# A change to a kernel

A Trainium2 kernel in raw Bass for eight cores. Each change is traced through the code before it is run; then its result is given, and at the end why.

## The inputs

From the reference program:

~~~python
kernel_name = 'mk_seq_preln_d1_jaxref_1024_02a35d'
def setup_inputs(seed: int = 0):
    np.random.seed(seed)
    _w = jnp.asarray
    def _L0_attn_setup():
        import jax, jax.numpy as jnp
        import numpy as np
        import math
        D_KEY = 64
        D_VALUE = 64
        NUM_HEADS = 16
        D_MODEL = D_VALUE * NUM_HEADS
        key = jax.random.key(seed)
        ks = jax.random.split(key, 5)
        B, N = (2, 2048)
        s = 1.0 / math.sqrt(D_MODEL)
        return {'x': jax.random.normal(ks[0], (B, N, D_MODEL), dtype=jnp.float32), 'Wq': jax.random.normal(ks[1], (D_MODEL, D_KEY * NUM_HEADS), dtype=jnp.float32) * s, 'Wk': jax.random.normal(ks[2], (D_MODEL, D_KEY * NUM_HEADS), dtype=jnp.float32) * s, 'Wv': jax.random.normal(ks[3], (D_MODEL, D_MODEL), dtype=jnp.float32) * s, 'Wp': jax.random.normal(ks[4], (D_MODEL, D_MODEL), dtype=jnp.float32) * s}
    _L0_attn_in = _L0_attn_setup()
    def _L0_ffn_setup():
        import jax, jax.numpy as jnp
        import numpy as np
        D_MODEL = 1024
        key = jax.random.key(seed)
        k_x, k_w, k_a1, k_a2 = jax.random.split(key, 4)
        x = jax.random.normal(k_x, (4, 2048, D_MODEL), dtype=jnp.float32)
        weight = jax.random.normal(k_w, (D_MODEL, D_MODEL), dtype=jnp.float32) * 0.02
        aux_weight1 = jax.random.normal(k_a1, (D_MODEL, D_MODEL), dtype=jnp.float32) * 0.02
        aux_weight2 = jax.random.normal(k_a2, (D_MODEL, D_MODEL), dtype=jnp.float32) * 0.02
        bias = jnp.zeros((D_MODEL,), dtype=jnp.float32)
        return {'x': x, 'weight': weight, 'aux_weight1': aux_weight1, 'aux_weight2': aux_weight2, 'bias': bias}
    _L0_ffn_in = _L0_ffn_setup()
    _d = {
        "L0_attn_x": _L0_attn_in["x"],
        "L0_attn_Wq": _L0_attn_in["Wq"],
        "L0_attn_Wk": _L0_attn_in["Wk"],
        "L0_attn_Wv": _L0_attn_in["Wv"],
        "L0_attn_Wp": _L0_attn_in["Wp"],
        "L0_ffn_weight": _L0_ffn_in["weight"],
        "L0_ffn_aux_weight1": _L0_ffn_in["aux_weight1"],
        "L0_ffn_aux_weight2": _L0_ffn_in["aux_weight2"],
        "L0_ffn_bias": _L0_ffn_in["bias"],
    }
    _x0 = _d["L0_attn_x"]
    _d["L0_attn_x"] = jax.random.normal(jax.random.fold_in(jax.random.key(seed), 1), (8, 2048, 1024), dtype=_x0.dtype)
    del _x0
    return _d
~~~

## The kernel

This version passes the check below.

~~~python
import contextlib
from collections import deque
import numpy as np
import ml_dtypes
import concourse.bass as bass
import concourse.mybir as mybir
from concourse.bass_utils import run_bass_kernel_spmd
F32 = mybir.dt.float32
BF16 = mybir.dt.bfloat16
AF = mybir.ActivationFunctionType
ALU = mybir.AluOpType
AX = mybir.AxisListType
N = 2048
D = 1024
NT = N // 128
NK = D // 128
NP = 8
EPS = 1e-5
VW = 96
PW = 66
TA = 4 * PW
GA = TA + 128
QC = 256
NSLOT = 3
BATCH = 2
NPB = 4
NXN = 4
NCQ = N // QC
MPI = 1024 // (2 * QC)
NU = NT // MPI
NQT = QC // 128
NPV = (NQT + 1) // 2
NFILL = 8 - 2 * NSLOT - NPV
class Sem:
    def __init__(self, handle, step):
        self.h = handle
        self.step = step
        self.n = 0
    def inc(self, instr):
        instr.then_inc(self.h, self.step)
        self.n += self.step
        return (self, self.n)
def build_program():
    nc = bass.Bass("TRN2", target_bir_lowering=False)
    x_d = nc.dram_tensor("x", [N, D], F32, kind="ExternalInput").ap()
    wqkv_d = nc.dram_tensor("wqkv", [3, NP, 128, NK * 128], F32, kind="ExternalInput").ap()
    big_d = {}
    for wn in ("w1t", "w2", "w3", "wp"):
        big_d[wn] = nc.dram_tensor(wn, [128, NK * D], F32, kind="ExternalInput").ap()
    bias_d = nc.dram_tensor("bias", [1, D], F32, kind="ExternalInput").ap()
    identb_d = nc.dram_tensor("identb", [128, 128], BF16, kind="ExternalInput").ap()
    identf_d = nc.dram_tensor("identf", [128, 128], F32, kind="ExternalInput").ap()
    out_d = nc.dram_tensor("out", [N, D], F32, kind="ExternalOutput").ap()
    ctx = contextlib.ExitStack()
    E = ctx.enter_context
    with ctx:
        def sb(name, cols, dt):
            return E(nc.sbuf_tensor(name, [128, cols], dt))
        S = sb("S", NK * N, BF16)
        aoT = sb("aoT", NP * N, BF16)
        qT = [sb(f"qT{i}", N, BF16) for i in range(2)]
        kT = [sb(f"kT{i}", N, BF16) for i in range(2)]
        v = [sb(f"v{i}", NT * 2 * VW, BF16) for i in range(2)]
        P = [sb(f"P{i}", 1024, BF16) for i in range(NPB)]
        wsl = [[sb(f"w{n}{i}", NK * 128, BF16) for i in range(2)] for n in "qkv"]
        bufA = sb("bufA", NK * D, BF16)
        bufB = sb("bufB", NK * D, BF16)
        bufC = sb("bufC", NK * D, BF16)
        xs = sb("xs", 6 * D, F32)
        xn = [sb(f"xn{i}", D, BF16) for i in range(NXN)]
        ao = [sb(f"ao{i}", QC, BF16) for i in range(2)]
        sq = [sb(f"sq{i}", N, BF16) for i in range(2)]
        identb = sb("identb_sb", 128, BF16)
        identf = sb("identf_sb", 128, F32)
        onesb = sb("onesb", 1, BF16)
        sixteenth = sb("sixteenth", 128, F32)
        biasb = sb("biasb", D, F32)
        mhalf = sb("mhalf", 1, F32)
        st6 = [sb(f"st6_{i}", 12, F32) for i in range(4)]
        mv = sb("mv", 2 * NT, F32)
        ve = sb("ve", NT, F32)
        rs = sb("rs", NT, F32)
        rs1 = sb("rs1", NT, F32)
        nm = sb("nm", NT, F32)
        ngm = sb("ngm", NT, F32)
        mv2 = sb("mv2", 2 * NT, F32)
        ve2 = sb("ve2", NT, F32)
        rs2 = sb("rs2", NT, F32)
        nm2 = sb("nm2", NT, F32)
        gm = sb("gm", 2, F32)
        g2 = sb("g2", 1, F32)
        cb = [sb(f"cb{i}", 1, F32) for i in range(2)]
        rc = [sb(f"rc{i}", 2 * NQT, F32) for i in range(2)]
        S_k = S[:].rearrange("p (k n) -> p k n", k=NK)
        ao_k = aoT[:].rearrange("p (k n) -> p k n", k=NP)
        A_k = bufA[:].rearrange("p (k n) -> p k n", k=NK)
        B_k = bufB[:].rearrange("p (k n) -> p k n", k=NK)
        A_h = bufA[:].rearrange("p (h k n) -> p h k n", h=2, k=NK)
        B_e = bufB[:].rearrange("p (e k n) -> p e k n", e=NK, k=NK)
        C_k = bufC[:].rearrange("p (k n) -> p k n", k=NK)
        wsl_k = [[w[:].rearrange("p (k n) -> p k n", k=NK) for w in ws] for ws in wsl]
        v_h = [t[:].rearrange("p (g c) -> p g c", c=VW) for t in v]
        aoT_f = aoT[:].bitcast(F32)
        bufC_f = bufC[:].bitcast(F32)
        x_tile = [aoT_f[:, D * t:D * (t + 1)] for t in range(8)]
        x_tile += [xs[:, D * t:D * (t + 1)] for t in range(6)]
        x_tile += [bufC_f[:, D * t:D * (t + 1)] for t in range(2)]
        S_f = S[:].bitcast(F32)
        xn2T = [S[:, 1024 * i:1024 * (i + 1)].rearrange("p (k n) -> p k n", k=NK) for i in range(3)]
        th = [S_f[:, 2048 + 1024 * i:2048 + 1024 * (i + 1)] for i in range(3)]
        sc = [E(nc.psum_tensor(f"sc{i}", [128, 1024], F32)) for i in range(NSLOT)]
        pv = [E(nc.psum_tensor(f"pv{i}", [128, 512], F32)) for i in range(NPV)]
        fl = [E(nc.psum_tensor(f"fl{i}", [128, 512], F32)) for i in range(NFILL)]
        bank = []
        for t in sc:
            bank += [t[:, 0:512], t[:, 512:1024]]
        PV0 = len(bank)
        bank += [t[:] for t in pv]
        FL0 = len(bank)
        bank += [t[:] for t in fl]
        bank_b = [b.bitcast(BF16) for b in bank]
        bank_free = [None] * 8
        TE, VE, SE, SP, GP = nc.tensor, nc.vector, nc.scalar, nc.sync, nc.gpsimd
        def esem(name):
            return Sem(E(nc.semaphore(name)), 1)
        def dsem(name):
            return Sem(E(nc.semaphore(name)), 16)
        s_te, s_ve, s_se, s_gp = esem("s_te"), esem("s_ve"), esem("s_se"), esem("s_gp")
        d_c = dsem("d_c")
        d_b = dsem("d_b")
        d_x = [dsem(f"d_x{t}") for t in range(NT)]
        d_w = [[dsem(f"d_w{n}{i}") for i in range(2)] for n in "qkv"]
        d_A = [dsem(f"d_A{i}") for i in range(4)]
        d_B = [dsem(f"d_B{i}") for i in range(4)]
        d_C = [dsem(f"d_C{i}") for i in range(4)]
        d_o = [dsem(f"d_o{i}") for i in range(3)]
        waited = {}
        def need(eng, *tokens):
            for tok in tokens:
                if tok is None:
                    continue
                sem, n = tok
                if waited.get((eng, sem), 0) < n:
                    eng.wait_ge(sem.h, n)
                    waited[(eng, sem)] = n
        for t in range(NT):
            x_rows = x_d[128 * t:128 * (t + 1), :]
            d_x[t].inc(SP.dma_start(x_tile[t], x_rows))
        x_in = [(d_x[t], 16) for t in range(NT)]
        d_c.inc(SE.dma_start(identb[:], identb_d))
        const_in = d_c.inc(SE.dma_start(identf[:], identf_d))
        def load_slice(n, p):
            return d_w[n][p % 2].inc(GP.dma_start(wsl[n][p % 2][:], wqkv_d[n, p]))
        w_in = {}
        half_in = s_gp.inc(GP.memset(mhalf[:], -0.5))
        need(SE, half_in)
        s_se.inc(SE.activation(nm2[:, 0:1], mhalf[:, 0:1], AF.Identity))
        GP.memset(sixteenth[:], -1.0 / 16.0)
        GP.memset(onesb[:], 1.0)
        for i in range(2):
            gp_ones = s_gp.inc(GP.memset(v[i][:], 1.0))
        def load_quarter(dst, sems, wn, i, after):
            need(GP, *after)
            return sems[i].inc(GP.dma_start(dst[:, 2048 * i:2048 * (i + 1)], big_d[wn][:, 2048 * i:2048 * (i + 1)]))
        quarters = deque()
        ring = {"banks": list(range(8)), "i": 0}
        def next_bank():
            b = ring["banks"][ring["i"] % len(ring["banks"])]
            ring["i"] += 1
            need(TE, bank_free[b])
            return b
        S_in = [[] for _ in range(4)]
        k_in, q_in, v_in = {}, {}, {}
        proj_mm = {}
        sq_in = {}
        g_mm = {}
        def proj_mms(n, p, g, b):
            need(TE, w_in[(n, p)], *S_in[g])
            for k in range(NK):
                ins = TE.matmul(bank[b], wsl_k[n][p % 2][:, k, :], S_k[:, k, 512 * g:512 * (g + 1)],
                                start=(k == 0), stop=(k == NK - 1))
                if k < NK - 1:
                    yield 1
            proj_mm[(n, p)] = s_te.inc(ins)
        def evict_qk(n, p, g, b, eng, sem):
            dst = (qT, kT)[n][p % 2][:, 512 * g:512 * (g + 1)]
            need(eng, proj_mm[(n, p)], qk_done.get(p - 2))
            (q_in, k_in)[n][(p, g)] = bank_free[b] = sem.inc(
                SE.copy(dst, bank[b]) if eng is SE else VE.tensor_copy(dst, bank[b]))
        def square(n, p, g):
            src = (qT, kT)[n][p % 2][:, 512 * g:512 * (g + 1)]
            need(VE, (q_in, k_in)[n][(p, g)], g_mm.get((n, p - 1)))
            sq_in[(n, p, g)] = s_ve.inc(VE.tensor_mul(sq[n][:, 512 * g:512 * (g + 1)], src, src))
        soon = []
        def unit_k(p, g):
            b = next_bank()
            yield from proj_mms(1, p, g, b)
            evict_qk(1, p, g, b, VE, s_ve)
            soon.append(lambda: square(1, p, g))
        def unit_q(p, g):
            b = next_bank()
            yield from proj_mms(0, p, g, b)
            evict_qk(0, p, g, b, VE, s_ve)
            soon.append(lambda: square(0, p, g))
        def v_mms(p, g, b):
            need(TE, w_in[(2, p)], *S_in[g])
            for j in range(4):
                t = 4 * g + j
                for k in range(NK):
                    ins = TE.matmul(bank[b][:, 128 * j:128 * (j + 1)], S_k[:, k, 128 * t:128 * (t + 1)],
                                    wsl_k[2][p % 2][:, k, :], start=(k == 0), stop=(k == NK - 1),
                                    skip_group_check=True)
                    if (j, k) != (3, NK - 1):
                        yield 0.25
            proj_mm[(2, p)] = s_te.inc(ins)
        def evict_v(p, g, b, eng, sem):
            dst = v_h[p % 2][:, 8 * g:8 * (g + 1), 0:64]
            src = bank[b].rearrange("p (g c) -> p g c", c=64)
            need(eng, proj_mm[(2, p)], pv_done.get(p - 2), gp_ones)
            v_in[(p, g)] = bank_free[b] = sem.inc(
                SE.copy(dst, src) if eng is SE else VE.tensor_copy(dst, src))
        def unit_v(p, g):
            b = next_bank()
            yield from v_mms(p, g, b)
            evict_v(p, g, b, VE, s_ve)
        def run(unit):
            for _ in unit:
                pass
        g_in = {}
        cb_in = {}
        def guard1(p, b, own):
            for n in range(2):
                need(TE, gp_ones, bank_free[b], *[sq_in[(n, p, g)] for g in range(4)])
                for t in range(NT):
                    ins = TE.matmul(bank[b][:, GA + NT * n + t:GA + NT * n + t + 1],
                                    sq[n][:, 128 * t:128 * (t + 1)],
                                    onesb[:], start=own, stop=True, skip_group_check=True)
                g_mm[(n, p)] = s_te.inc(ins)
            def evict():
                need(VE, g_mm[(1, p)], g_in.get("gm_read"))
                g_in["gm"] = bank_free[b] = s_ve.inc(VE.tensor_reduce(
                    gm[:], bank[b][:, GA:GA + 2 * NT].rearrange("p (n t) -> p n t", n=2), AX.X, ALU.max))
            return evict
        def guard2(p, b, own):
            need(TE, g_in["gm"], const_in, bank_free[b])
            mm = g_in["gm_read"] = s_te.inc(TE.matmul(bank[b][0:2, TA:TA + 128], gm[:], identf[:],
                                                      start=own, stop=True, skip_group_check=True))
            def evict():
                need(VE, mm, g_in.get("g2_read"))
                m = g_in["g2"] = s_ve.inc(VE.reduce_max(g2[0:2, :], bank[b][0:2, TA:TA + 128], axis=AX.X))
                if not own:
                    need(VE, m)
                    m = s_ve.inc(VE.memset(bank[b][:, TA:TA + 128], 0.0))
                bank_free[b] = m
            return evict
        def guard3(p, b, own):
            need(TE, g_in["g2"], gp_ones, bank_free[b])
            mm = g_in["g2_read"] = s_te.inc(TE.matmul(bank[b][:, GA:GA + 1], sixteenth[0:2, :], g2[0:2, :],
                                                      start=own, stop=True, skip_group_check=True))
            def evict():
                need(VE, mm, exp_done.get(p - 2))
                cb_in[p] = bank_free[b] = s_ve.inc(VE.tensor_copy(cb[p % 2][:], bank[b][:, GA:GA + 1]))
            return evict
        fold = {"w12": [], "w123": {}}
        def unit_w12(e, ch):
            b = next_bank()
            assert A_in[(ch, 3)] and B_in[e | 1]
            for k in range(NK):
                need(TE, A_in[(ch, k // 2)], B_in[e | 1])
                ins = TE.matmul(bank[b], B_e[:, e, k, :], A_h[:, ch, k, :], start=(k == 0), stop=(k == NK - 1))
                if k < NK - 1:
                    yield 1
            fold["w12_mm"] = s_te.inc(ins)
            need(VE, fold["w12_mm"])
            fold["w12_in"] = bank_free[b] = s_ve.inc(
                VE.tensor_copy(C_k[:, e, 512 * ch:512 * (ch + 1)], bank[b]))
            if (e, ch) == (0, 0):
                for i in range(4):
                    quarters.append(lambda t, i=i: load_half_quarter(1, i, [fold["w12_mm"], t]))
            if (e, ch) == (NK - 1, 1):
                fold["w3_in"] = []
                for i in range(4):
                    quarters.append(lambda t, i=i: fold["w3_in"].append(
                        load_quarter(bufA, d_A, "w3", i, [fold["w12_mm"], t])))
        def unit_w123(ct, fh):
            b = next_bank()
            need(TE, fold["w12_in"])
            for k in range(NK):
                need(TE, fold["w3_in"][k // 2])
                ins = TE.matmul(bank[b], C_k[:, k, 128 * ct:128 * (ct + 1)],
                                A_k[:, k, 512 * fh:512 * (fh + 1)], start=(k == 0), stop=(k == NK - 1))
                if k < NK - 1:
                    yield 1
            fold["w123_mm"] = s_te.inc(ins)
            need(VE, fold["w123_mm"], fold["w12_mm"])
            fold["w123_in"] = bank_free[b] = s_ve.inc(
                VE.tensor_copy(B_k[:, ct, 512 * fh:512 * (fh + 1)], bank[b]))
            if (ct, fh) == (NK - 1, 1):
                fold["wp_in"] = []
                for i in range(4):
                    quarters.append(lambda t, i=i: fold["wp_in"].append(
                        load_quarter(bufC, d_C, "wp", i, [fold["w123_mm"], t])))
        qk_mm, exp_in, pv_mm = {}, {}, {}
        qk_done, exp_done, pv_done = {}, {}, {}
        norm_in, ao_mm, aoT_in = {}, {}, {}
        iters = [(p, c, u) for p in range(NP) for c in range(NCQ) for u in range(NU)]
        def emit_qk(t):
            p, c, u = iters[t]
            s = t % NSLOT
            need(TE, bank_free[2 * s], bank_free[2 * s + 1])
            need(TE, q_in[(p, (QC * c) // 512)])
            for i in range(MPI):
                m = MPI * u + i
                need(TE, k_in[(p, m // 4)])
                for h in range(2):
                    ins = TE.matmul(sc[s][:, 512 * h + QC * i:512 * h + QC * (i + 1)],
                                    kT[p % 2][64 * h:64 * (h + 1), 128 * m:128 * (m + 1)],
                                    qT[p % 2][64 * h:64 * (h + 1), QC * c:QC * (c + 1)],
                                    start=True, stop=True, tile_position=(64 * h, 0),
                                    skip_group_check=True)
            qk_mm[t] = s_te.inc(ins)
            qk_done[p] = qk_mm[t]
        def emit_exp(t):
            p, c, u = iters[t]
            s = t % NSLOT
            need(SE, qk_mm[t], cb_in[p], pv_mm.get(t - NPB))
            exp_in[t] = s_se.inc(SE.activation(P[t % NPB][:], sc[s][:], AF.Exp,
                                               bias=cb[p % 2][:], scale=0.125))
            bank_free[2 * s] = bank_free[2 * s + 1] = exp_done[p] = exp_in[t]
        def emit_pv(t):
            p, c, u = iters[t]
            need(TE, exp_in[t], bank_free[PV0])
            for i in range(MPI):
                m = MPI * u + i
                need(TE, v_in[(p, m // 4)])
                for qt in range(NQT):
                    for h in range(2):
                        col = PW * (qt * 2 + h)
                        off = 512 * h + QC * i + 128 * qt
                        ins = TE.matmul(bank[PV0][:, col:col + 65],
                                        P[t % NPB][:, off:off + 128],
                                        v[p % 2][:, VW * (2 * m + h):VW * (2 * m + h) + 65],
                                        start=(u == 0 and i == 0 and qt == 0 and h == 0),
                                        stop=(u == NU - 1 and i == MPI - 1), skip_group_check=True)
            pv_mm[t] = s_te.inc(ins)
            pv_done[p] = pv_mm[t]
        def emit_norm(p, c):
            i = (p * NCQ + c) % 2
            nb = 2 * NQT
            need(VE, pv_done[p], norm_in.get((p * NCQ + c) - 2))
            sums = bank[PV0][:, 0:PW * nb].rearrange("p (g c) -> p g c", c=PW)
            m = s_ve.inc(VE.reciprocal(rc[i][:], sums[:, :, 64]))
            need(VE, m, ao_mm.get((p * NCQ + c) - 2))
            norm_in[p * NCQ + c] = bank_free[PV0] = s_ve.inc(VE.tensor_tensor(
                ao[i][:].rearrange("p (g c) -> p g c", c=64), sums[:, :, 0:64],
                rc[i][:].unsqueeze(2).to_broadcast([128, nb, 64]), ALU.mult))
        def turn_half(p, c, qt):
            i = (p * NCQ + c) % 2
            area = bank[PV0][:, TA:TA + 128]
            need(TE, norm_in[p * NCQ + c], const_in, bank_free[PV0])
            mm = ao_mm[p * NCQ + c] = s_te.inc(TE.matmul(area, ao[i][:, 128 * qt:128 * (qt + 1)], identb[:],
                                                         start=False, stop=True, skip_group_check=True))
            need(VE, mm)
            m = aoT_in[(p, c)] = s_ve.inc(VE.tensor_copy(
                ao_k[:, p, QC * c + 128 * qt:QC * c + 128 * (qt + 1)], area))
            if qt < NQT - 1:
                need(VE, m)
                m = s_ve.inc(VE.memset(area, 0.0))
            bank_free[PV0] = m
        def turn_last(p, c, b):
            i = (p * NCQ + c) % 2
            need(TE, norm_in[p * NCQ + c], const_in)
            for qt in range(NQT):
                ins = TE.transpose(bank_b[b][:, 128 * qt:128 * (qt + 1)],
                                   ao[i][:, 128 * qt:128 * (qt + 1)], identb[:])
            mm = ao_mm[p * NCQ + c] = s_te.inc(ins)
            need(VE, mm)
            aoT_in[(p, c)] = bank_free[b] = s_ve.inc(
                VE.tensor_copy(ao_k[:, p, QC * c:QC * (c + 1)], bank_b[b][:, 0:QC]))
        xr = {}
        x1_in, add_done, x2_in, xn2_in, t2_mm, xn2T_in, ff_mm, tanh_in, th_in, out_in = ({} for _ in range(10))
        xn_read = {}
        wp_add = {}
        stage = {"tail": False}
        late = []
        norm_later = []
        def scalar_soon(thunk):
            if stage["tail"]:
                thunk()
            else:
                late.append(thunk)
        def reload(t):
            need(SP, add_done.get(t - 6), xn_in[8 + t % 6])
            xr[t] = d_x[t].inc(SP.dma_start(xs[:, D * (t % 6):D * (t % 6 + 1)], x_d[128 * t:128 * (t + 1), :]))
        def x1_tile(t):
            return xs[:, D * (t % 6):D * (t % 6 + 1)]
        def emit_base(t):
            need(GP, xr[t], rs1_in)
            x1_in[t] = s_gp.inc(GP.tensor_scalar(x1_tile(t), x1_tile(t), rs1[:, t:t + 1], nm[:, t:t + 1],
                                                 ALU.mult, ALU.add))
        early = {}
        def wp_mms(t, fh, b, ks):
            for k in ks:
                ins = TE.matmul(bank[b], ao_k[:, k, 128 * t:128 * (t + 1)],
                                C_k[:, k, 512 * fh:512 * (fh + 1)], start=(k == ks[0]), stop=(k == ks[-1]))
                if k != ks[-1]:
                    yield 1
            mm = s_te.inc(ins)
            need(VE, mm, x1_in[t], early.get((t, fh)))
            xh = x1_tile(t)[:, 512 * fh:512 * (fh + 1)]
            wp_add[(t, fh)] = bank_free[b] = s_ve.inc(VE.tensor_add(xh, xh, bank[b]))
        def unit_wp_early(t, fh):
            b = next_bank()
            need(TE, *fold["wp_in"], aoT_in[(NP - 2, (128 * t) // QC)])
            yield from wp_mms(t, fh, b, range(NP - 1))
            early[(t, fh)] = wp_add[(t, fh)]
        def unit_wp(t, fh):
            b = next_bank()
            need(TE, *fold["wp_in"], aoT_in[(NP - 1, (128 * t) // QC)])
            yield from wp_mms(t, fh, b, range(NP - 1, NP) if (t, fh) in early else range(NP))
            if stage["tail"]:
                x1_stats(t, fh)
            else:
                soon.append(lambda: x1_stats(t, fh))
        def x1_stats(t, fh):
            need(VE, wp_add[(t, fh)])
            st = st6[t % 4]
            m = s_ve.inc(VE.bn_stats(st[:, 6 * fh:6 * (fh + 1)], x1_tile(t)[:, 512 * fh:512 * (fh + 1)]))
            if fh == 1:
                need(VE, m)
                m = s_ve.inc(VE.bn_aggr(mv2[:, 2 * t:2 * t + 2], st[:]))
                need(VE, m)
                m = s_ve.inc(VE.tensor_scalar(ve2[:, t:t + 1], mv2[:, 2 * t + 1:2 * t + 2], EPS, None, ALU.add))
                need(GP, m, gp_ones)
                m = s_gp.inc(GP.tensor_tensor(rs2[:, t:t + 1], ve2[:, t:t + 1], mhalf[:, 0:1], ALU.pow))
                need(GP, m)
                m = s_gp.inc(GP.tensor_scalar(nm2[:, t:t + 1], mv2[:, 2 * t:2 * t + 1], rs2[:, t:t + 1],
                                              -1.0, ALU.mult, ALU.mult))
                def normalise():
                    if stage["tail"]:
                        need(SE, m, xn_read.get(t - NXN), wp_add[(t, 1)])
                        xn2_in[t] = s_se.inc(SE.activation(xn[t % NXN][:], x1_tile(t), AF.Identity,
                                                           bias=nm2[:, t:t + 1], scale=rs2[:, t:t + 1]))
                    else:
                        need(GP, m, xn_read.get(t - NXN), wp_add[(t, 1)])
                        xn2_in[t] = s_gp.inc(GP.tensor_scalar(xn[t % NXN][:], x1_tile(t), rs2[:, t:t + 1],
                                                              nm2[:, t:t + 1], ALU.mult, ALU.add))
                if stage["tail"]:
                    norm_later.append(normalise)
                else:
                    normalise()
        def unit_t2(t):
            b = next_bank()
            need(TE, xn2_in[t])
            for k in range(NK):
                ins = TE.transpose(bank_b[b][:, 128 * k:128 * (k + 1)], xn[t % NXN][:, 128 * k:128 * (k + 1)],
                                   identb[:])
                if k < NK - 1:
                    yield 0.25
            xn_read[t] = s_te.inc(ins)
            eng, sem = (SE, s_se) if stage["tail"] else (VE, s_ve)
            need(eng, xn_read[t], ff_mm.get(t - 3), proj_mm[(0, NP - 1)], proj_mm[(1, NP - 1)],
                 proj_mm[(2, NP - 1)])
            dst, src = S[:, 1024 * (t % 3):1024 * (t % 3 + 1)], bank_b[b][:, 0:1024]
            xn2T_in[t] = bank_free[b] = sem.inc(SE.copy(dst, src) if stage["tail"] else VE.tensor_copy(dst, src))
        def last_tile():
            t = NT - 1
            sums = []
            def add_and_store(h, c0, w, m):
                need(VE, m)
                m = s_ve.inc(VE.tensor_add(h, h, x1_tile(t)[:, c0:c0 + w]))
                need(SP, m)
                d_o[t % 3].inc(SP.dma_start(out_d[128 * t:128 * (t + 1), c0:c0 + w], h))
            for c0, w in ((0, 512), (512, 256), (768, 256)):
                b = next_bank()
                need(TE, fold["w123_in"], xn2T_in[t])
                for k in range(NK):
                    ins = TE.matmul(bank[b][:, 0:w], xn2T[t % 3][:, k, :], B_k[:, k, c0:c0 + w],
                                    start=(k == 0), stop=(k == NK - 1))
                ff_mm[t] = s_te.inc(ins)
                need(VE, ff_mm[t], out_in.get(t - 3), bias_in)
                h = th[t % 3][:, c0:c0 + w]
                m = bank_free[b] = s_ve.inc(VE.tensor_add(h, bank[b][:, 0:w], biasb[:, c0:c0 + w]))
                need(SE, m)
                m = s_se.inc(SE.activation(h, h, AF.Tanh))
                sums.append((h, c0, w, m))
                if c0 == 768:
                    for args in sums:
                        add_and_store(*args)
            return
            yield
        def unit_ff(t, fh):
            b = next_bank()
            need(TE, fold["w123_in"], xn2T_in[t])
            for k in range(NK):
                ins = TE.matmul(bank[b], xn2T[t % 3][:, k, :], B_k[:, k, 512 * fh:512 * (fh + 1)],
                                start=(k == 0), stop=(k == NK - 1))
                if k < NK - 1:
                    yield 1
            ff_mm[t] = s_te.inc(ins)
            need(VE, ff_mm[t], out_in.get(t - 3), bias_in)
            h = th[t % 3][:, 512 * fh:512 * (fh + 1)]
            m0 = bank_free[b] = s_ve.inc(VE.tensor_add(h, bank[b], biasb[:, 512 * fh:512 * (fh + 1)]))
            def rest():
                need(SE, m0)
                m = s_se.inc(SE.activation(h, h, AF.Tanh))
                need(GP, m, wp_add[(t, fh)])
                add_done[t] = s_gp.inc(GP.tensor_add(h, h, x1_tile(t)[:, 512 * fh:512 * (fh + 1)]))
                if fh == 1:
                    need(SP, add_done[t])
                    out_in[t] = d_o[t % 3].inc(SP.dma_start(out_d[128 * t:128 * (t + 1), :], th[t % 3]))
                    if t + 6 < NT:
                        reload(t + 6)
            scalar_soon(rest)
        t1_mm = {}
        xn_in = {}
        xn1 = [xn[i] if i < NXN else P[i - NXN] for i in range(2 * NXN)]
        def ln1_tile(t):
            need(VE, x_in[t])
            st = st6[t % 4]
            for h in range(2):
                m = s_ve.inc(VE.bn_stats(st[:, 6 * h:6 * (h + 1)], x_tile[t][:, 512 * h:512 * (h + 1)]))
            need(VE, m)
            m = s_ve.inc(VE.bn_aggr(mv[:, 2 * t:2 * t + 2], st[:]))
            need(VE, m)
            s_ve.inc(VE.tensor_scalar(ngm[:, t:t + 1], mv[:, 2 * t:2 * t + 1], -1.0, None, ALU.mult))
            m = s_ve.inc(VE.tensor_scalar(ve[:, t:t + 1], mv[:, 2 * t + 1:2 * t + 2], EPS, None, ALU.add))
            need(GP, m, gp_ones)
            m = s_gp.inc(GP.tensor_tensor(rs[:, t:t + 1], ve[:, t:t + 1], mhalf[:, 0:1], ALU.pow))
            if t % 4 == 0:
                need(GP, m)
                nm_in[t] = s_gp.inc(GP.tensor_tensor(nm[:, t:t + 1], ngm[:, t:t + 1], rs[:, t:t + 1], ALU.mult))
                return
            eng, sem = (VE, s_ve) if t == NT - 1 else (GP, s_gp)
            need(eng, m, t1_mm.get(t - 2 * NXN))
            xn_in[t] = sem.inc(eng.tensor_scalar(xn1[t % (2 * NXN)][:], x_tile[t], ngm[:, t:t + 1],
                                                 rs[:, t:t + 1], ALU.add, ALU.mult))
        nm_in = {}
        def ln1_se(t):
            need(SE, nm_in[t], t1_mm.get(t - 2 * NXN))
            xn_in[t] = s_se.inc(SE.activation(xn1[t % (2 * NXN)][:], x_tile[t], AF.Identity,
                                              bias=nm[:, t:t + 1], scale=rs[:, t:t + 1]))
        def ln1_turn(t, eng, sem):
            b = next_bank()
            need(TE, xn_in[t], const_in)
            for k in range(NK):
                ins = TE.transpose(bank_b[b][:, 128 * k:128 * (k + 1)],
                                   xn1[t % (2 * NXN)][:, 128 * k:128 * (k + 1)], identb[:])
            t1_mm[t] = s_te.inc(ins)
            need(eng, t1_mm[t])
            dst = S_k[:, :, 128 * t:128 * (t + 1)]
            src = bank_b[b][:, 0:1024].rearrange("p (k n) -> p k n", k=NK)
            bank_free[b] = sem.inc(SE.copy(dst, src) if eng is SE else VE.tensor_copy(dst, src))
            S_in[t // 4].append(bank_free[b])
        def first_proj(n, p, g):
            b = next_bank()
            run(v_mms(p, g, b) if n == 2 else proj_mms(n, p, g, b))
            return b
        need(TE, const_in)
        for _ in range(20):
            TE.matmul(bank[7][:, 0:128], identb[:], identb[:], start=True, stop=True)
        need(GP, x_in[0])
        w_in[(1, 0)] = load_slice(1, 0)
        for t in range(4):
            ln1_tile(t)
            if t == 0:
                ln1_se(0)
            if t == 1:
                w_in[(0, 0)] = load_slice(0, 0)
            ln1_turn(t, SE, s_se)
            for _ in range((8, 12, 14, 8)[t]):
                TE.matmul(bank[7][:, 0:128], identb[:], identb[:], start=True, stop=True)
        w_in[(2, 0)] = load_slice(2, 0)
        for g in range(NT // 4 - 1):
            t0 = 4 * g + 4
            ln1_tile(t0)
            ln1_tile(t0 + 1)
            ln1_se(t0)
            bk = first_proj(1, 0, g)
            bq = first_proj(0, 0, g)
            evict_qk(1, 0, g, bk, SE, s_se)
            ln1_turn(t0, SE, s_se)
            evict_qk(0, 0, g, bq, SE, s_se)
            ln1_turn(t0 + 1, SE, s_se)
            ln1_tile(t0 + 2)
            ln1_tile(t0 + 3)
            if g == 0:
                w_in[(1, 1)] = load_slice(1, 1)
                ln1_turn(6, SE, s_se)
                ln1_turn(7, SE, s_se)
                evict_v(0, 0, first_proj(2, 0, 0), SE, s_se)
            elif g == 1:
                bv = first_proj(2, 0, 1)
                ln1_turn(10, SE, s_se)
                evict_v(0, 1, bv, SE, s_se)
                ln1_turn(11, SE, s_se)
                evict_qk(1, 1, 0, first_proj(1, 1, 0), SE, s_se)
            else:
                for h in range(3):
                    square(1, 0, h)
                    square(0, 0, h)
                ln1_turn(14, SE, s_se)
                bv = first_proj(2, 0, 2)
                ln1_turn(15, VE, s_ve)
                evict_v(0, 2, bv, SE, s_se)
                evict_qk(1, 1, 1, first_proj(1, 1, 1), SE, s_se)
        b = first_proj(1, 0, 3)
        evict_qk(1, 0, 3, b, VE, s_ve)
        square(1, 0, 3)
        b = first_proj(0, 0, 3)
        evict_qk(0, 0, 3, b, SE, s_se)
        square(0, 0, 3)
        evict_qk(1, 1, 2, first_proj(1, 1, 2), SE, s_se)
        ring["banks"] = [7, 4, 5, 6]
        ring["i"] = 0
        b = next_bank()
        values = v_mms(0, 3, b)
        for _ in range(8):
            next(values)
        guard1(0, next_bank(), True)()
        for t in range(BATCH):
            emit_qk(t)
        guard2(0, next_bank(), True)()
        for _ in range(8):
            next(values)
        guard3(0, next_bank(), True)()
        run(values)
        evict_v(0, 3, b, VE, s_ve)
        for g in range(3):
            square(1, 1, g)
        need(GP, x_in[NT - 1])
        for n in (0, 2):
            w_in[(n, 1)] = load_slice(n, 1)
        A_in, B_in = {}, {}
        def load_half_quarter(ch, i, after):
            need(GP, *after)
            c0 = 4096 * ch + 1024 * i
            A_in[(ch, i)] = d_A[i].inc(GP.dma_start(bufA[:, c0:c0 + 1024], big_d["w1t"][:, c0:c0 + 1024]))
        def load_columns(e, after):
            need(GP, *after)
            B_in[e] = d_B[e // 2].inc(GP.dma_start(bufB[:, 1024 * e:1024 * (e + 1)],
                                                   big_d["w2"][:, 1024 * e:1024 * (e + 1)]))
        for i in range(4):
            quarters.append(lambda t, i=i: load_half_quarter(0, i, [t]))
        for e in range(NK):
            quarters.append(lambda t, e=e: load_columns(e, [t]))
        need(VE, xn_in[NT - 4], xn_in[NT - 2])
        s_ve.inc(VE.tensor_mul(nm[:], ngm[:], rs[:]))
        rs1_in = s_ve.inc(VE.tensor_scalar(rs1[:], rs[:], 1.0, None, ALU.add))
        ring["banks"] = [FL0]
        units = deque()
        cur = []
        def advance(cost):
            while not cur and units:
                unit = units.popleft()
                c = next(unit, None)
                if c is not None:
                    cur.append(unit)
                    cost -= c
            while cur and cost > 0:
                c = next(cur[0], None)
                if c is None:
                    cur.pop()
                else:
                    cost -= c
        def finish():
            if cur:
                run(cur.pop())
        folds = deque()
        for j in range(16):
            folds.append(lambda j=j: unit_w12(j % NK, j // NK))
        for j in range(16):
            folds.append(lambda j=j: unit_w123(j // 2, j % 2))
        N_FOLD = [8, 4, 4, 4, 4, 4, 4]
        def queue_pair(p):
            if p > 0:
                units.append(unit_v(p, 3))
            if p + 1 == NP:
                for t, fh in ((4, 1), (5, 0), (5, 1)):
                    units.append(unit_wp_early(t, fh))
                return
            mine = [folds.popleft() for _ in range(N_FOLD[p])]
            keys = [lambda g=g: unit_k(p + 1, g) for g in range(3 if p == 0 else 0, 4)]
            queries = [lambda g=g: unit_q(p + 1, g) for g in range(4)]
            values = [lambda g=g: unit_v(p + 1, g) for g in range(3)]
            for make in mine + keys + queries + values if p == NP - 2 else keys + queries + values + mine:
                units.append(make())
        LAG = 3
        def end_step(t):
            while norm_later:
                norm_later.pop(0)()
            if 6 <= t + 2 < NT:
                scalar_soon(lambda: emit_base(t + 2))
            return
            yield
        def push_tail(t):
            units.append(unit_wp(t, 0))
            if t >= LAG:
                units.append(unit_ff(t - LAG, 0))
            units.append(unit_wp(t, 1))
            if t >= LAG:
                units.append(unit_ff(t - LAG, 1))
            if t >= 1:
                units.append(unit_t2(t - 1))
            units.append(end_step(t))
        def push_chunk(c):
            for t in range((QC * c) // 128, (QC * (c + 1)) // 128):
                push_tail(t)
        guards = {(5, 0): guard1, (6, 0): guard2, (7, 0): guard3}
        late_guards = {(6, 2): guard1, (7, 0): guard2, (7, 2): guard3}
        n_iter = len(iters)
        PERP = NCQ * NU
        for t0 in range(0, n_iter, BATCH):
            p, c, u = iters[t0]
            step = u // BATCH
            if t0 % PERP == 0:
                queue_pair(p)
                if p == NP - 2:
                    need(SP, pv_mm[t0 - 1])
                    for t in range(6):
                        reload(t)
                        emit_base(t)
            if (p, c, step) == (1, 3, 0):
                bias_in = d_b.inc(GP.dma_start(biasb[:], bias_d.partition_broadcast(128)))
            if (step == 0 and c in ((5, 6, 7) if p == 0 else (1, 2, 3))) and p + 2 < NP:
                n = (1, 0, 2)[(c - 1) % 4]
                need(GP, proj_mm[(n, p)], pv_mm.get(t0 - 1))
                w_in[(n, p + 2)] = load_slice(n, p + 2)
            if quarters and (step == 1 or (p == 0 and step == 3)):
                quarters.popleft()(pv_mm.get(t0 - 1))
            for t in range(t0, t0 + BATCH):
                emit_exp(t)
            while late:
                late.pop(0)()
            for t in range(t0 + BATCH, min(t0 + 2 * BATCH, n_iter)):
                emit_qk(t)
            if cur and step % 2:
                finish()
            else:
                advance(4)
            for t in range(t0, t0 + BATCH):
                emit_pv(t)
            prev = (p, c - 1) if c else (p - 1, NCQ - 1)
            guard = (late_guards if p == NP - 2 else guards).get((c, step))
            evict = guard(p + 1, PV0, False) if guard and p + 1 < NP else None
            if step in (1, 2) and prev[0] >= 0:
                turn_half(*prev, step - 1)
                if step == 2 and p == NP - 1 and c:
                    push_chunk(c - 1)
            if evict:
                evict()
            if step == NU // BATCH - 1:
                emit_norm(p, c)
            while soon:
                soon.pop(0)()
        finish()
        while soon:
            soon.pop(0)()
        while late:
            late.pop(0)()
        stage["tail"] = True
        ring["banks"] = list(range(8))
        ring["i"] = 0
        for _ in range(2):
            run(units.popleft())
        turn_last(NP - 1, NCQ - 1, next_bank())
        push_chunk(NCQ - 1)
        for t, fh in ((NT - 3, 0), (NT - 3, 1), (NT - 2, 0)):
            units.append(unit_ff(t, fh))
        units.append(unit_t2(NT - 1))
        units.append(unit_ff(NT - 2, 1))
        units.append(last_tile())
        while units:
            run(units.popleft())
        for s in d_o:
            SP.wait_ge(s.h, s.n)
        nc.all_engine_barrier()
    return nc
_NC_CACHE = {}
def _get_nc():
    if "nc" not in _NC_CACHE:
        _NC_CACHE["nc"] = build_program()
    return _NC_CACHE["nc"]
def _rows(w):
    w = np.asarray(w, dtype=np.float32)
    return np.ascontiguousarray(w.reshape(NK, 128, -1).transpose(1, 0, 2).reshape(128, -1))
def _columns(w, parts):
    w = np.asarray(w, dtype=np.float32)
    return np.ascontiguousarray(w.reshape(NK, 128, parts, -1).transpose(1, 2, 0, 3).reshape(128, -1))
def _slices(w):
    w = np.asarray(w, dtype=np.float32)
    return w.reshape(NK, 128, NP, 128).transpose(2, 1, 0, 3).reshape(NP, 128, NK * 128)
def kernel(L0_attn_x, L0_attn_Wq, L0_attn_Wk, L0_attn_Wv, L0_attn_Wp,
           L0_ffn_weight, L0_ffn_aux_weight1, L0_ffn_aux_weight2, L0_ffn_bias):
    x = np.ascontiguousarray(np.asarray(L0_attn_x, dtype=np.float32))
    shared = {
        "wqkv": np.ascontiguousarray(np.stack([_slices(L0_attn_Wq), _slices(L0_attn_Wk), _slices(L0_attn_Wv)])),
        "wp": _rows(L0_attn_Wp),
        "w1t": _columns(np.asarray(L0_ffn_weight, dtype=np.float32).T, 2),
        "w2": _columns(L0_ffn_aux_weight1, NK),
        "w3": _rows(L0_ffn_aux_weight2),
        "bias": np.ascontiguousarray(np.asarray(L0_ffn_bias, dtype=np.float32).reshape(1, D)),
        "identb": np.eye(128, dtype=ml_dtypes.bfloat16),
        "identf": np.eye(128, dtype=np.float32),
    }
    nc = _get_nc()
    in_maps = [{"x": np.ascontiguousarray(x[b]), **shared} for b in range(8)]
    res = run_bass_kernel_spmd(nc, in_maps, core_ids=list(range(8)))
    return np.stack([r["out"] for r in res.results], axis=0)
~~~

## The check

Each version is built for the chip and then run in the instruction-level simulator with its race detector on. The run must end, and the outputs must be finite and agree with the reference within bounds. A version can fail by a data race, a semaphore race, a deadlock, NaN or inf, wrong values, a read of memory that it has not written, or a refusal by the build. The simulator fills memory that was never written with NaN and refuses most reads of bytes that still belong to an earlier tile.

## Change 1, to the kernel above

~~~diff
--- before.py
+++ after.py
@@ -398,6 +398,7 @@
             need(GP, xr[t], rs1_in)
             x1_in[t] = s_gp.inc(GP.tensor_scalar(x1_tile(t), x1_tile(t), rs1[:, t:t + 1], nm[:, t:t + 1],
                                                  ALU.mult, ALU.add))
+        xn2T_half = {}
         early = {}
         def wp_mms(t, fh, b, ks):
             for k in ks:
@@ -462,19 +463,26 @@
             need(eng, xn_read[t], ff_mm.get(t - 3), proj_mm[(0, NP - 1)], proj_mm[(1, NP - 1)],
                  proj_mm[(2, NP - 1)])
             dst, src = S[:, 1024 * (t % 3):1024 * (t % 3 + 1)], bank_b[b][:, 0:1024]
+            if t == NT - 1:
+                xn2T_in[t] = s_se.inc(SE.copy(dst[:, 0:512], src[:, 0:512]))
+                xn2T_half[t] = bank_free[b] = s_se.inc(SE.copy(dst[:, 512:1024], src[:, 512:1024]))
+                return
             xn2T_in[t] = bank_free[b] = sem.inc(SE.copy(dst, src) if stage["tail"] else VE.tensor_copy(dst, src))
         def last_tile():
             t = NT - 1
             sums = []
             def add_and_store(h, c0, w, m):
-                need(VE, m)
-                m = s_ve.inc(VE.tensor_add(h, h, x1_tile(t)[:, c0:c0 + w]))
+                eng, sem = (GP, s_gp) if w == 512 else (VE, s_ve)
+                need(eng, m)
+                m = sem.inc(eng.tensor_add(h, h, x1_tile(t)[:, c0:c0 + w]))
                 need(SP, m)
                 d_o[t % 3].inc(SP.dma_start(out_d[128 * t:128 * (t + 1), c0:c0 + w], h))
             for c0, w in ((0, 512), (512, 256), (768, 256)):
                 b = next_bank()
                 need(TE, fold["w123_in"], xn2T_in[t])
                 for k in range(NK):
+                    if k == NK // 2:
+                        need(TE, xn2T_half[t])
                     ins = TE.matmul(bank[b][:, 0:w], xn2T[t % 3][:, k, :], B_k[:, k, c0:c0 + w],
                                     start=(k == 0), stop=(k == NK - 1))
                 ff_mm[t] = s_te.inc(ins)
~~~

### Trace

1. Hunks in order.
   - An empty dict `xn2T_half` is created before `early = {}`.
   - `unit_t2`: at `t == NT - 1` the one copy of 1024 bf16 columns becomes two SE copies of 512, each incrementing `s_se`. They run from bank `b` to `S[:, 0:1024]`, followed by a bare `return`.
   - `add_and_store`: the w = 512 add moves from VE/`s_ve` to GP/`s_gp`.
   - `last_tile`: TE needs `xn2T_half[t]` at k = 4.

2. Does the new branch in `unit_t2` run on the engine that took the waits? t = 15 is reached only through `units.append(unit_t2(NT - 1))`, after `stage["tail"] = True`, so `eng, sem` is `(SE, s_se)`. The `need(eng, xn_read[t], ff_mm.get(t - 3), ...)` above it therefore binds SE. Both copies sit behind the eight transposes, and behind `ff_mm[12]`, the last reader of `xn2T[0]`. `push_tail(15)` asks for `unit_t2(14)`, so there is no second t = 15 call. The function is a generator, so `return` merely ends it.

3. Shapes: 15 % 3 = 0, so `dst` is `S[:, 0:1024]`. The first copy fills columns 0-511, which is k = 0..3 of `xn2T[0]` at 128 columns each; the second fills 512-1023, k = 4..7. The sources are bf16 reads at bytes 0 and 1024 of a 2 KiB bank, aligned, and the writes go to SBUF. Both slices are in range, and together they cover what the single copy covered.

4. Can the bank be reused while the second copy still reads? `bank_free[b]` takes the second copy's token. Tail allocation rotates through eight banks; `unit_ff(14, 1)` takes the next one and `last_tile` the three after it, so none is `b`. No TE write meets the SE read.

5. Does TE read half-filled data? With the first copy at `s_se` value n, the second is n + 1. `need(TE, fold["w123_in"], xn2T_in[t])` waits for n at least, which covers k = 0..3. At k = 4, `NK // 2`, `need(TE, xn2T_half[t])` waits for n + 1 before the matmul on columns 512-639. The `waited` table can drop that wait only if TE already waited for n + 1 or more. The second and third trips (c0 = 512, 768) come later on TE and inherit it. No other line reads `xn2T_in[15]`: pushed `unit_ff` calls stop at 12, and the explicit ones are 13 and 14.

6. Could that mid-group wait deadlock? The second copy directly follows the first on SE, and neither depends on a `last_tile` matmul. SE reaches the Tanh calls afterwards. No cycle forms.

7. GP add, c0 = 0: it reads and writes `th[0][:, 0:512]` and reads `x1_tile(15)[:, 0:512]`. GP waits on `m`, the Tanh's `s_se` token. That Tanh waited for the VE bias add, which waited for `ff_mm[15]` and `out_in[12]`, the earlier store from `th[0]`. The buffer is therefore free and filled.

8. Who orders GP against the last writer of `x1_tile(15)`, the VE `wp_add[(15, 0)]`? The add waits on no such token directly. However, `x1_stats(15, 1)` already ran `need(GP, m, gp_ones)` with the `ve2` token, later in `s_ve` than both wp_adds. The Tanh chain also passes through a later VE increment. The Trainium skill describes the VectorE queue as strict FIFO, and the VE statistics waited on `wp_add` explicitly. The suspicion is answered by two separate paths.

9. Is GP legal here? `h` and `x1_tile` are fp32 in SBUF, with no PSUM operand, so the skill's ban on GpSimd touching PSUM is not met. Earlier `rest()` adds have the same form. The VE adds cover 512-767 and 768-1023, disjoint from GP's columns. The shared port can only delay one engine.

10. Stores: SP needs the `s_gp` token for the first and `s_ve` tokens for the others. They go to disjoint output columns and all increment `d_o[0]`. The wait for `out_in[12]` precedes the bias adds and hence these increments, so they cannot help meet it. The final `SP.wait_ge(s.h, s.n)` waits for the full total. The count is still three stores.

11. Each dict key exists before use: `xn2T_half[15]` is set while `unit_t2(15)` is drained, ahead of `last_tile()` in `units`. The generator body is evaluated only when run, so lookup is in time.

12. Weighing: the riskiest new access is TE's read of columns 512-1023, closed by `need(TE, xn2T_half[t])` at k = 4. Next is GP's read of x1, closed by `need(GP, m, gp_ones)`. The arithmetic is unchanged, so a pass is expected.

Verdict before the run: it passes the check (chance of passing: 95 in 100).

### Result

The version passed the check.

## Why change 1 passed

A near version failed with a data race:

~~~text
PsumBankConflict: PSUM bank conflict (core 0): Activation READ(fl0) and the earlier DVE READ(fl0) both use PSUM bank 7, partitions 0-31, and nothing orders them: the earlier instruction is DVE instruction #744 and engine Activation is only synchronized with DVE instructions through #743.
Prior Instruction I-13210 : DVE TensorCopy out=[dt.bfloat16@S_set:[[16384, 128], [1, 512]]] in=[dt.bfloat16@fl0_set:[[1024, 128], [1, 512]]]  update:S[s_ve]++1
Current Instruction I-13211 : ACT TensorCopy out=[dt.bfloat16@S_set+512:[[16384, 128], [1, 512]]] in=[dt.bfloat16@fl0_set+512:[[1024, 128], [1, 512]]]  update:S[s_se]++1
~~~

From that version to this one:

~~~diff
--- before.py
+++ after.py
@@ -465,7 +465,5 @@
             dst, src = S[:, 1024 * (t % 3):1024 * (t % 3 + 1)], bank_b[b][:, 0:1024]
             if t == NT - 1:
-                need(VE, xn_read[t], ff_mm.get(t - 3), proj_mm[(0, NP - 1)], proj_mm[(1, NP - 1)],
-                     proj_mm[(2, NP - 1)])
-                xn2T_in[t] = s_ve.inc(VE.tensor_copy(dst[:, 0:512], src[:, 0:512]))
+                xn2T_in[t] = s_se.inc(SE.copy(dst[:, 0:512], src[:, 0:512]))
                 xn2T_half[t] = bank_free[b] = s_se.inc(SE.copy(dst[:, 512:1024], src[:, 512:1024]))
                 return
~~~

The easiest break is the split read of one PSUM bank. The eight transposes for t = 15 land in one bank. Both copies out of it now run on SE: `xn2T_in[t] = s_se.inc(SE.copy(dst[:, 0:512], src[:, 0:512]))`, then the copy to `xn2T_half[t]`. The PSUM page makes the bank and quadrant the unit, not the address, and it counts ScalarE reading beside VectorE reading as a collision. With both copies on SE, no second engine reads the bank, and the skill calls the ScalarE queue strict FIFO.

The near version put the first half on VE. Its message names exactly that pair: DVE TensorCopy I-13210 and ACT TensorCopy I-13211, both reading `fl0`, bank 7, with Activation synchronized with DVE only through #743 while the copy is #744. Disjoint columns did not help.

The other accesses are ordered too. `need(TE, xn2T_half[t])` at k = 4 guards columns 512 to 1023 of `S`. `bank_free[b]` carries the second copy's token. GP's add waits for the Tanh token, whose VE bias add follows both `wp_add` values for t = 15, and `need(GP, m, gp_ones)` covers them as well.

On a chip. No chip run of this version is shown, and a pass in the simulator leaves that open.

The trace in hindsight. The forecast was right. Steps 2 and 5 decided it: both copies sit on SE behind the transposes, and TE waits for the second half before k = 4. The counts hold: 15 % 3 = 0, 4 × 128 = 512 columns, source byte 1024, three stores. A gap remains: step 4 tested only TE's reuse of the bank and never asked whether two readers on different engines could collide, the fault the near version met. The pass, with the code, settles the doubts over GP's read of `x1_tile(15)` and over a stall inside the matmul group.

To carry over. When one PSUM evacuation is split in two to let a consumer start early, check that both halves stay on one engine or are ordered by a semaphore, since the PSUM page counts two engines reading disjoint columns of the same bank and quadrant as a collision.
